# Opening layer norm interleaved batch by batch on the vector engine, and the last batch's FP4 quantisation tail moved from GpSimd to the vector engine

A Trainium2 kernel in raw Bass, reviewed for correctness before it was run.

## The reference

~~~python
import numpy as np
import jax
import jax.numpy as jnp
def _softmax(x, axis=-1):
    return jax.nn.softmax(x, axis=axis)
def _gelu(x):
    return jax.nn.gelu(x, approximate=True)
def _silu(x):
    return jax.nn.silu(x)
def _sigmoid(x):
    return jax.nn.sigmoid(x)
def _layernorm(x, axis=-1, eps=1e-05):
    m = jnp.mean(x, axis=axis, keepdims=True)
    v = jnp.var(x, axis=axis, keepdims=True)
    return (x - m) / jnp.sqrt(v + eps)
def _scatter_add(tgt, idx, src, axis=0):
    return tgt.at[idx].add(src)
def _segment_sum(src, seg, n):
    return jax.ops.segment_sum(src, seg, n)
kernel_name = 'mk_sandwich_d2_jaxref_r8_576b14'
def setup_inputs(seed: int=0):
    np.random.seed(seed)
    _w = jnp.asarray
    def _L0_attn_setup():
        import jax, jax.numpy as jnp
        import numpy as np
        NUM_BLOCKS = 4
        B, S, D = (4, 512, 128)
        A, FF = (128, 512)
        LN_EPS = 1e-06
        def _ln(x, s, b):
            m = jnp.mean(x, axis=-1, keepdims=True)
            v = jnp.mean(jnp.square(x - m), axis=-1, keepdims=True)
            return (x - m) * jax.lax.rsqrt(v + LN_EPS) * s + b
        key = jax.random.key(seed)
        ks = jax.random.split(key, 8)
        w = lambda k, shape: jax.random.normal(k, shape, dtype=jnp.float32) * 0.02
        return {'x': jax.random.normal(ks[0], (B, S, D), dtype=jnp.float32), 'Wq': w(ks[1], (NUM_BLOCKS, D, A)), 'bq': jnp.zeros((NUM_BLOCKS, A), jnp.float32), 'Wk': w(ks[2], (NUM_BLOCKS, D, A)), 'bk': jnp.zeros((NUM_BLOCKS, A), jnp.float32), 'Wv': w(ks[3], (NUM_BLOCKS, D, A)), 'bv': jnp.zeros((NUM_BLOCKS, A), jnp.float32), 'Wo': w(ks[4], (NUM_BLOCKS, A, D)), 'bo': jnp.zeros((NUM_BLOCKS, D), jnp.float32), 'ln1_s': jnp.ones((NUM_BLOCKS, D), jnp.float32), 'ln1_b': jnp.zeros((NUM_BLOCKS, D), jnp.float32), 'W1': w(ks[5], (NUM_BLOCKS, D, FF)), 'b1': jnp.zeros((NUM_BLOCKS, FF), jnp.float32), 'W2': w(ks[6], (NUM_BLOCKS, FF, D)), 'b2': jnp.zeros((NUM_BLOCKS, D), jnp.float32), 'ln2_s': jnp.ones((NUM_BLOCKS, D), jnp.float32), 'ln2_b': jnp.zeros((NUM_BLOCKS, D), jnp.float32)}
    _L0_attn_in = _L0_attn_setup()
    def _L0_ffn_setup():
        import jax, jax.numpy as jnp
        import numpy as np
        B, S, H, F, G = (8, 256, 128, 512, 128)
        EPS = 1e-05
        def _dequant(q, scales, g):
            K, N = q.shape
            w = (q.astype(jnp.float32) - 128.0).reshape(K // g, g, N) * scales[:, None, :]
            return w.reshape(K, N)
        key = jax.random.key(seed)
        ks = jax.random.split(key, 8)
        x = jax.random.normal(ks[0], (B, S, H), dtype=jnp.float32)
        ln_gamma = jnp.ones((H,), jnp.float32)
        ln_beta = jnp.zeros((H,), jnp.float32)
        fc1_q = jax.random.randint(ks[1], (H, F), 0, 32, dtype=jnp.int32)
        fc2_q = jax.random.randint(ks[2], (F, H), 0, 32, dtype=jnp.int32)
        fc1_scales = jax.random.uniform(ks[3], (H // G, F), jnp.float32) * 0.02 + 0.001
        fc2_scales = jax.random.uniform(ks[4], (F // G, H), jnp.float32) * 0.02 + 0.001
        fc1_bias = jax.random.normal(ks[5], (F,), jnp.float32) * 0.02
        fc2_bias = jax.random.normal(ks[6], (H,), jnp.float32) * 0.02
        return {'x': x, 'ln_gamma': ln_gamma, 'ln_beta': ln_beta, 'fc1_q': fc1_q, 'fc1_scales': fc1_scales, 'fc1_bias': fc1_bias, 'fc2_q': fc2_q, 'fc2_scales': fc2_scales, 'fc2_bias': fc2_bias}
    _L0_ffn_in = _L0_ffn_setup()
    def _L1_attn_setup():
        import jax, jax.numpy as jnp
        import numpy as np
        C_EXP = 8.0
        key = jax.random.key(seed)
        k1, k2, k3, k4 = jax.random.split(key, 4)
        B, T, D = (8, 512, 128)
        x = jax.random.normal(k1, (B, T, D), dtype=jnp.float32)
        W_r = jax.random.normal(k2, (D, D), dtype=jnp.float32) * (1.0 / np.sqrt(D))
        W_i = jax.random.normal(k3, (D, D), dtype=jnp.float32) * (1.0 / np.sqrt(D))
        lambd = jax.random.normal(k4, (D,), dtype=jnp.float32)
        return {'x': x, 'W_r': W_r, 'W_i': W_i, 'lambd': lambd}
    _L1_attn_in = _L1_attn_setup()
    def _L1_ffn_setup():
        import jax, jax.numpy as jnp
        import numpy as np
        BLOCK = 16
        _GRID = jnp.array([0.0, 0.5, 1.0, 1.5, 2.0, 3.0, 4.0, 6.0], dtype=jnp.float32)
        _MID = jnp.array([0.25, 0.75, 1.25, 1.75, 2.5, 3.5, 5.0], dtype=jnp.float32)
        def fp4_quant_dequant(x):
            shape = x.shape
            xb = x.reshape(shape[:-1] + (shape[-1] // BLOCK, BLOCK))
            scale = jnp.max(jnp.abs(xb), axis=-1, keepdims=True) / 6.0
            scale = jnp.maximum(scale, jnp.float32(1e-12))
            xn = xb / scale
            idx = jnp.searchsorted(_MID, jnp.abs(xn))
            q = _GRID[idx] * jnp.sign(xn) * scale
            return q.reshape(shape)
        def fp4_linear(x, w):
            xq = fp4_quant_dequant(x)
            wq = fp4_quant_dequant(w)
            return jnp.einsum('bsk,nk->bsn', xq, wq)
        key = jax.random.key(seed)
        k1, k2, k3, k4 = jax.random.split(key, 4)
        H, I = (128, 352)
        x = jax.random.normal(k1, (4, 512, H), dtype=jnp.float32)
        w_gate = jax.random.normal(k2, (I, H), dtype=jnp.float32) * 0.02
        w_up = jax.random.normal(k3, (I, H), dtype=jnp.float32) * 0.02
        w_down = jax.random.normal(k4, (H, I), dtype=jnp.float32) * 0.02
        return {'x': x, 'w_gate': w_gate, 'w_up': w_up, 'w_down': w_down}
    _L1_ffn_in = _L1_ffn_setup()
    _d = {'L0_attn_x': _L0_attn_in['x'], 'L0_attn_Wq': _L0_attn_in['Wq'], 'L0_attn_bq': _L0_attn_in['bq'], 'L0_attn_Wk': _L0_attn_in['Wk'], 'L0_attn_bk': _L0_attn_in['bk'], 'L0_attn_Wv': _L0_attn_in['Wv'], 'L0_attn_bv': _L0_attn_in['bv'], 'L0_attn_Wo': _L0_attn_in['Wo'], 'L0_attn_bo': _L0_attn_in['bo'], 'L0_attn_ln1_s': _L0_attn_in['ln1_s'], 'L0_attn_ln1_b': _L0_attn_in['ln1_b'], 'L0_attn_W1': _L0_attn_in['W1'], 'L0_attn_b1': _L0_attn_in['b1'], 'L0_attn_W2': _L0_attn_in['W2'], 'L0_attn_b2': _L0_attn_in['b2'], 'L0_attn_ln2_s': _L0_attn_in['ln2_s'], 'L0_attn_ln2_b': _L0_attn_in['ln2_b'], 'L0_ffn_ln_gamma': _L0_ffn_in['ln_gamma'], 'L0_ffn_ln_beta': _L0_ffn_in['ln_beta'], 'L0_ffn_fc1_q': _L0_ffn_in['fc1_q'], 'L0_ffn_fc1_scales': _L0_ffn_in['fc1_scales'], 'L0_ffn_fc1_bias': _L0_ffn_in['fc1_bias'], 'L0_ffn_fc2_q': _L0_ffn_in['fc2_q'], 'L0_ffn_fc2_scales': _L0_ffn_in['fc2_scales'], 'L0_ffn_fc2_bias': _L0_ffn_in['fc2_bias'], 'L1_attn_W_r': _L1_attn_in['W_r'], 'L1_attn_W_i': _L1_attn_in['W_i'], 'L1_attn_lambd': _L1_attn_in['lambd'], 'L1_ffn_w_gate': _L1_ffn_in['w_gate'], 'L1_ffn_w_up': _L1_ffn_in['w_up'], 'L1_ffn_w_down': _L1_ffn_in['w_down']}
    _x0 = _d['L0_attn_x']
    _d['L0_attn_x'] = jax.random.normal(jax.random.fold_in(jax.random.key(seed), 1), (8, 512, 128), dtype=_x0.dtype)
    del _x0
    return _d
def reference(L0_attn_x, L0_attn_Wq, L0_attn_bq, L0_attn_Wk, L0_attn_bk, L0_attn_Wv, L0_attn_bv, L0_attn_Wo, L0_attn_bo, L0_attn_ln1_s, L0_attn_ln1_b, L0_attn_W1, L0_attn_b1, L0_attn_W2, L0_attn_b2, L0_attn_ln2_s, L0_attn_ln2_b, L0_ffn_ln_gamma, L0_ffn_ln_beta, L0_ffn_fc1_q, L0_ffn_fc1_scales, L0_ffn_fc1_bias, L0_ffn_fc2_q, L0_ffn_fc2_scales, L0_ffn_fc2_bias, L1_attn_W_r, L1_attn_W_i, L1_attn_lambd, L1_ffn_w_gate, L1_ffn_w_up, L1_ffn_w_down):
    def _L0_attn_ref(x, Wq, bq, Wk, bk, Wv, bv, Wo, bo, ln1_s, ln1_b, W1, b1, W2, b2, ln2_s, ln2_b):
        import jax, jax.numpy as jnp
        import numpy as np
        NUM_BLOCKS = 4
        B, S, D = (4, 512, 128)
        A, FF = (128, 512)
        LN_EPS = 1e-06
        def _ln(x, s, b):
            m = jnp.mean(x, axis=-1, keepdims=True)
            v = jnp.mean(jnp.square(x - m), axis=-1, keepdims=True)
            return (x - m) * jax.lax.rsqrt(v + LN_EPS) * s + b
        for i in range(NUM_BLOCKS):
            residual = x
            q = x @ Wq[i] + bq[i]
            k = x @ Wk[i] + bk[i]
            v = x @ Wv[i] + bv[i]
            Q = jax.nn.elu(q) + 1.0
            K = jax.nn.elu(k) + 1.0
            KV = jnp.einsum('nsh,nsh->nh', K, v, precision='highest')
            Ksum = jnp.sum(K, axis=1)
            Z = 1.0 / (Q * Ksum[:, None, :] + 1e-06)
            V = Q * KV[:, None, :] * Z
            a = jax.nn.gelu(V @ Wo[i] + bo[i])
            a = jax.nn.gelu(a)
            x = _ln(a + residual, ln1_s[i], ln1_b[i])
            residual = x
            h = jax.nn.gelu(x @ W1[i] + b1[i])
            f = jax.nn.gelu(h @ W2[i] + b2[i])
            x = _ln(f + residual, ln2_s[i], ln2_b[i])
        return x
    def _L0_ffn_ref(x, ln_gamma, ln_beta, fc1_q, fc1_scales, fc1_bias, fc2_q, fc2_scales, fc2_bias):
        import jax, jax.numpy as jnp
        import numpy as np
        B, S, H, F, G = (8, 256, 128, 512, 128)
        EPS = 1e-05
        def _dequant(q, scales, g):
            K, N = q.shape
            w = (q.astype(jnp.float32) - 128.0).reshape(K // g, g, N) * scales[:, None, :]
            return w.reshape(K, N)
        residual = x
        mu = jnp.mean(x, axis=-1, keepdims=True)
        var = jnp.mean(jnp.square(x - mu), axis=-1, keepdims=True)
        h = (x - mu) * jax.lax.rsqrt(var + EPS) * ln_gamma + ln_beta
        hf = h.reshape(-1, H)
        w1 = _dequant(fc1_q, fc1_scales, G)
        y = hf @ w1 + fc1_bias
        y = jax.nn.silu(y)
        w2 = _dequant(fc2_q, fc2_scales, G)
        z = y @ w2 + fc2_bias
        return residual + 0.5 * z.reshape(residual.shape)
    def _L1_attn_ref(x, W_r, W_i, lambd):
        import jax, jax.numpy as jnp
        import numpy as np
        C_EXP = 8.0
        r = jax.nn.sigmoid(jnp.einsum('btd,ed->bte', x, W_r))
        i = jax.nn.sigmoid(jnp.einsum('btd,ed->bte', x, W_i))
        log_a = C_EXP * r * jax.nn.log_sigmoid(lambd)
        a = jnp.exp(log_a)
        b = jnp.sqrt(jnp.maximum(1.0 - jnp.exp(2.0 * log_a), 0.0)) * (i * x)
        def combine(c1, c2):
            a1, b1 = c1
            a2, b2 = c2
            return (a1 * a2, a2 * b1 + b2)
        _, h = jax.lax.associative_scan(combine, (a, b), axis=1)
        return h
    def _L1_ffn_ref(x, w_gate, w_up, w_down):
        import jax, jax.numpy as jnp
        import numpy as np
        BLOCK = 16
        _GRID = jnp.array([0.0, 0.5, 1.0, 1.5, 2.0, 3.0, 4.0, 6.0], dtype=jnp.float32)
        _MID = jnp.array([0.25, 0.75, 1.25, 1.75, 2.5, 3.5, 5.0], dtype=jnp.float32)
        def fp4_quant_dequant(x):
            shape = x.shape
            xb = x.reshape(shape[:-1] + (shape[-1] // BLOCK, BLOCK))
            scale = jnp.max(jnp.abs(xb), axis=-1, keepdims=True) / 6.0
            scale = jnp.maximum(scale, jnp.float32(1e-12))
            xn = xb / scale
            idx = jnp.searchsorted(_MID, jnp.abs(xn))
            q = _GRID[idx] * jnp.sign(xn) * scale
            return q.reshape(shape)
        def fp4_linear(x, w):
            xq = fp4_quant_dequant(x)
            wq = fp4_quant_dequant(w)
            return jnp.einsum('bsk,nk->bsn', xq, wq)
        gate = fp4_linear(x, w_gate)
        y = fp4_linear(x, w_up)
        h = jax.nn.silu(gate) * y
        return fp4_linear(h, w_down)
    x = L0_attn_x
    x = x + _layernorm(_L0_attn_ref(_layernorm(x, axis=-1), L0_attn_Wq, L0_attn_bq, L0_attn_Wk, L0_attn_bk, L0_attn_Wv, L0_attn_bv, L0_attn_Wo, L0_attn_bo, L0_attn_ln1_s, L0_attn_ln1_b, L0_attn_W1, L0_attn_b1, L0_attn_W2, L0_attn_b2, L0_attn_ln2_s, L0_attn_ln2_b), axis=-1)
    x = x + _layernorm(_L0_ffn_ref(_layernorm(x, axis=-1), L0_ffn_ln_gamma, L0_ffn_ln_beta, L0_ffn_fc1_q, L0_ffn_fc1_scales, L0_ffn_fc1_bias, L0_ffn_fc2_q, L0_ffn_fc2_scales, L0_ffn_fc2_bias), axis=-1)
    x = x + _layernorm(_L1_attn_ref(_layernorm(x, axis=-1), L1_attn_W_r, L1_attn_W_i, L1_attn_lambd), axis=-1)
    x = x + _layernorm(_L1_ffn_ref(_layernorm(x, axis=-1), L1_ffn_w_gate, L1_ffn_w_up, L1_ffn_w_down), axis=-1)
    return x
_drawn_inputs = setup_inputs
def setup_inputs(seed=0):
    import zlib
    import numpy as np
    out = dict(_drawn_inputs(seed))
    spreads = {'L0_attn_bq': (0.0, 2.0),
     'L0_attn_bk': (0.0, 2.0),
     'L0_attn_bv': (0.0, 0.1),
     'L0_attn_bo': (0.0, 0.1),
     'L0_attn_ln1_s': (1.0, 0.2),
     'L0_attn_ln1_b': (0.0, 0.1),
     'L0_attn_b1': (0.0, 0.1),
     'L0_attn_b2': (0.0, 0.1),
     'L0_attn_ln2_s': (1.0, 0.2),
     'L0_attn_ln2_b': (0.0, 0.1),
     'L0_ffn_ln_gamma': (1.0, 0.2),
     'L0_ffn_ln_beta': (0.0, 0.1)}
    factors = {'L0_attn_Wq': 171.611,
     'L0_attn_Wk': 6.082,
     'L0_attn_Wv': 3.145,
     'L0_ffn_fc1_bias': 4.758,
     'L0_ffn_fc2_bias': 23.225}
    for name, (base, spread) in spreads.items():
        noise = np.random.default_rng([zlib.crc32(name.encode()), seed]).standard_normal(out[name].shape)
        drawn = base * np.exp(spread * noise) if base else spread * noise
        out[name] = jnp.asarray(drawn.astype(out[name].dtype))
    for name, factor in factors.items():
        out[name] = (out[name] * factor).astype(out[name].dtype)
    return out
~~~

## The kernel before

This version passed the check below.

Parts that the change does not touch are left out, as marked.

~~~python
from contextlib import ExitStack
import concourse.bass as bass
from concourse import mybir
ALU = mybir.AluOpType
ACT = mybir.ActivationFunctionType
AX = mybir.AxisListType
F32 = mybir.dt.float32
F32R = mybir.dt.float32r
I32 = mybir.dt.int32
ds = bass.ds
P = 128
NB = 8
S = 512
C = S // P
BLOCKS = 4
FF = 512
K = FF // P
INNER = 352
JW = [128, 128, 96]
QB = 16
XB = P // QB
HB = INNER // QB
EPS_IN, EPS = 1e-6, 1e-5
QSTEPS = 9
A_BQ, A_BK, A_BV, A_COLS = 384, 385, 386, 387
B_W1, B_W2 = P, P + FF
B_BO, B_S1, B_C1, B_B1, B_B2, B_S2, B_C2, B_COLS = 1152, 1153, 1154, 1155, 1159, 1160, 1161, 1162
LN_BLOCKS = NB
PAIRS = NB // 2
LN_FFN = 0
LN_SCAN = LN_FFN + 4 * PAIRS
LN_OUT = NB + 2 * NB * BLOCKS
def sandwich(nc, x, wa, wb, wri, vecs, q1, q2, s1, s2, b2, wgu, wd, out):
    with ExitStack() as ctx:
        def sb(name, shape, dt=F32):
            return ctx.enter_context(nc.sbuf_tensor(name, shape, dt))
        def sem(name):
            return ctx.enter_context(nc.semaphore(name))
# ... lines 39 to 118 left out
        bank = [ctx.enter_context(nc.psum_tensor(f"bank{n}", [P, S], F32)) for n in range(8)]
# ... lines 120 to 136 left out
        def tok(ap):
            return ap.rearrange("p (c d) -> p c d", c=C)
        def row(t, b):
            return t[:, ds(b * S, S)]
        def wait(eng, name, value):
            eng.wait_ge(s[name], value)
            eng.sem_inc(s["waits_passed"], 1)
        def blocked(t, blocks):
            return t[:, 0:blocks * QB].rearrange("p (n e) -> p n e", e=QB)
        def spread(t, blocks):
            return t[:, 0:blocks].unsqueeze(2).broadcast_to([P, blocks, QB])
        block = ctx.enter_context(nc.Block())
        @block.sync
        def _(sp):
            for b in range(NB):
                sp.dma_start(tok(row(res, b)), x[b].rearrange("(c p) d -> p c d", p=P)).then_inc(x_in[b], 16)
                if b == 1:
                    sp.dma_start(wri_sb[:], wri).then_inc(s["wri_in"], 16)
# ... lines 155 to 163 left out
            for n in range(2):
                sp.dma_start(wgu_sb[:, 3 * n:3 * n + 2, :],
                             wgu[n, 0:2 * P].rearrange("(j p) d -> p j d", p=P)).then_inc(s["fp4_in"], 16)
                sp.dma_start(wgu_sb[0:JW[2], 3 * n + 2, :], wgu[n, 2 * P:INNER]).then_inc(s["fp4_in"], 16)
            sp.dma_start(wd_sb[:], wd).then_inc(s["fp4_in"], 16)
            with sp.Fori(1, BLOCKS) as i:
                sp.wait_ge(s["vT_ready"], i * NB)
                sp.dma_start(wa_sb[:], wa[ds(i, 1)].rearrange("o p n -> (o p) n")).then_inc(s["wa_in"], 16)
                sp.wait_ge(s["xT_ready"], i * NB + NB)
                sp.dma_start(wb_sb[:], wb[ds(i, 1)].rearrange("o p n -> (o p) n")).then_inc(s["wb_in"], 16)
            with sp.Fori(0, NB) as b:
                sp.wait_ge(s["o_added"], b + 1)
                sp.dma_start(out[ds(b, 1)].rearrange("o (c p) d -> p (o c) d", p=P),
                             tok(row(res, b))).then_inc(s["out_sent"], 16)
            sp.wait_ge(s["out_sent"], 16 * NB)
        @block.gpsimd
        def _(pool):
# ... lines 181 to 199 left out
            def add_to_res(done, signal, src, b):
                wait(pool, done, b + 1)
                pool.tensor_tensor(row(res, b), row(res, b), src[:], ALU.add).then_inc(s[signal], 1)
            with pool.Fori(0, NB // 2) as it:
                for p in range(2):
# ... lines 205 to 208 left out
            pool.wait_ge(s["w1f_step"], 2)
            pool.tensor_tensor(w1f[:], w1f[:], s1_sb[:], ALU.mult).then_inc(s["w1f_step"], 1)
            pool.tensor_tensor(w2f[:], w2f[:], s2_sb[:], ALU.mult).then_inc(s["w1f_step"], 1)
            pool.tensor_scalar(b2h[:], b2h[:], 0.5, None, ALU.mult).then_inc(s["w1f_step"], 1)
            pool.wait_ge(s["w1f_step"], 5)
            def sum1(t, b, par):
                wait(pool, "g2_done", t + 1)
                pool.tensor_tensor(asum[par][:], attn[par][:], row(xT, b), ALU.add).then_inc(s["sum1_done"], 1)
            def sum2(t, par):
                pool.wait_ge(s["fg_done"], t + 1)
                pool.tensor_tensor(r2[:], fS[:], x1T[par][:], ALU.add).then_inc(s["sum2_done"], 1)
            with pool.Fori(0, BLOCKS) as i:
# ... lines 221 to 224 left out
                pool.wait_ge(s["w1h_ready"], i + 1)
                pool.tensor_tensor(w1l[:], w1, w1h[:].bitcast(F32), ALU.subtract).then_inc(s["w1l_ready"], 1)
                sum1(t0, 0, 0)
                sum1(t0 + 1, 1, 1)
# ... lines 229 to 291 left out
            def minus_mean(m, jx):
                pool.wait_ge(s["prstd_ready"], m + 1)
                pool.tensor_tensor(prs2[:, 1, :], prs[:, 1, :], pmv[:, 1, :, 0], ALU.mult)\
                    .then_inc(s["prs2_step"], 1)
                wait(pool, "prs2_step", jx * 2 + (4 * PAIRS + 1))
                pool.tensor_scalar(prs2[:, 1, :], prs2[:, 1, :], -1.0, None, ALU.mult).then_inc(s["prs2_step"], 1)
            def quant_tail(q, m, t, scale, dst, blocks):
                w = blocks * QB
                pool.wait_ge(s["quant_half"], q + 1)
                pool.tensor_tensor(t[:, 0:w], t[:, 0:w], m[:, 0:w], ALU.subtract)\
                    .then_inc(s["quant_sub"], 1)
                pool.wait_ge(s["quant_sub"], q + 1)
                pool.tensor_tensor(dst, blocked(t, blocks), spread(scale, blocks), ALU.mult)\
                    .then_inc(s["quant_done"], 1)
            def scan_step(j, m, prev=True, body=True):
                if body:
                    inv_std2(m, 0)
                if prev:
                    inv_std2(m + int(body), 1)
                    minus_mean(m + int(body), j - 1)
                if body:
                    for p in range(2):
                        add_to_res("s_normed", "s_added", nrm[p], j * 2 + p)
                if prev:
                    for p in range(2):
                        quant_tail(j * 2 + (p - 2), qmx[p], qtx[p], scl[p], blocked(xh[p], C * XB), C * XB)
            scan_step(0, LN_SCAN, prev=False)
            with pool.Fori(1, PAIRS) as j:
                scan_step(j, j * 2 + (LN_SCAN - 1))
            scan_step(PAIRS, LN_SCAN + 2 * PAIRS - 1, body=False)
            def out_norm(b, par):
                n = b + LN_OUT
                inv_std(n, par, EPS)
                pool.wait_ge(s["rstd_ready"], n + 1)
                pool.tensor_tensor(nmr[:, par, :], rstd[:, par, :], mv[:, par, :, 0], ALU.mult)\
                    .then_inc(s["nmr_step"], 1)
                wait(pool, "nmr_step", b * 2 + 1)
                pool.tensor_scalar(nmr[:, par, :], nmr[:, par, :], -1.0, None, ALU.mult).then_inc(s["nmr_step"], 1)
                add_to_res("o_normed", "o_added", nrm[par], b)
            def fp4_step(b, par, prev=True):
                quant_tail(b + NB, qm[par], qt[par], scl[par], hq[par].rearrange("p c (n e) -> p (c n) e", e=QB),
                           C * HB)
                if prev:
                    out_norm(b - 1, 1 - par)
            fp4_step(0, 0, prev=False)
            with pool.Fori(0, NB // 2 - 1) as j:
                for u in range(2):
                    fp4_step(j * 2 + (1 + u), 1 - u)
            fp4_step(NB - 1, 1)
            out_norm(NB - 1, 1)
        @block.scalar
        def _(act):
            act.wait_ge(s["wri_turned"], 1)
            act.activation(wriT[:].rearrange("p w d -> p (w d)"), bank[0][:, 0:2 * P], ACT.Identity)\
               .then_inc(s["wri_ready"], 1)
            with act.Fori(0, NB // 2) as it:
                for p in range(2):
                    wait(act, "x_turned", it * 2 + p + 1)
                    act.activation(row(xT, it * 2 + p), bank[6 + p][:], ACT.Identity).then_inc(s["xT_ready"], 1)
            act.wait_ge(s["const_ready"], 3)
            act.preload_act_table_set("natural_log_exp_and_others")
            act.wait_ge(s["vec_in"], 16)
            act.activation(lam[:, 0:1], vec_sb[:, 6:7], ACT.Abs).then_inc(s["lam_step"], 1)
            act.wait_ge(s["lam_step"], 1)
            act.activation(lam[:, 1:2], lam[:, 0:1], ACT.Exp, scale=-1.0).then_inc(s["lam_step"], 1)
            act.wait_ge(s["lam_step"], 2)
            act.activation(lam[:, 2:3], lam[:, 1:2], ACT.Ln, bias=1.0).then_inc(s["lam_step"], 1)
            def exps(t0, b, par, now, late):
                if now:
                    act.wait_ge(s["q_done"], t0 + b + 1)
                    act.activation(eQ[par], bank[2 + par][:], ACT.Relu, bias=nbias[:, 0:1], scale=-1.0)\
                       .then_inc(s["qneg_done"], 1)
                    act.wait_ge(s["k_done"], t0 + b + 1)
                    act.activation(eK[par], bank[par][:], ACT.Relu, bias=nbias[:, 1:2], scale=-1.0)\
                       .then_inc(s["kneg_done"], 1)
                    act.wait_ge(s["qneg_done"], t0 + b + 1)
                    act.activation(eQ[par], eQ[par], ACT.Exp, scale=-1.0).then_inc(s["qexp_done"], 1)
                if late:
                    act.wait_ge(s["k_ready"], t0 + b)
                    act.activation(inv[1 - par], Q[1 - par], ACT.Ln, bias=eps_col[:],
                                   scale=ksum[:, 1 - par:2 - par]).then_inc(s["log_done"], 1)
                if now:
                    act.wait_ge(s["kneg_done"], t0 + b + 1)
                    act.activation(eK[par], eK[par], ACT.Exp, scale=-1.0).then_inc(s["kexp_done"], 1)
                if late:
                    act.wait_ge(s["log_done"], t0 + b)
                    act.activation(inv[1 - par], inv[1 - par], ACT.Exp, scale=-1.0)\
                       .then_inc(s["inv_done"], 1)
            def first_exps(i):
                wait(act, "bias_ready", i + 1)
                exps(i * NB, 0, 0, True, False)
            first_exps(0)
            def block_rows(i, nxt=True):
                t0, n0 = i * NB, i * (2 * NB) + LN_BLOCKS
# ... lines 386 to 413 left out
                def scale2(n, b):
                    wait(act, "x_turned", n + 1)
                    act.activation(row(xT, b), bank[7][:], ACT.Identity, bias=wb_sb[:, B_C2:B_C2 + 1],
                                   scale=wb_sb[:, B_S2:B_S2 + 1]).then_inc(s["xT_ready"], 1)
                def step(b, par, ln, prev=True, prev2=True, nxt=True, nxt2=True):
                    if prev:
# ... lines 420 to 451 left out
            act.wait_ge(s["vec_in"], 16)
            act.wait_ge(s["xT_ready"], NB + NB * BLOCKS)
            def renorm(j):
                act.wait_ge(s["prs2_step"], j * 4 + 4)
# ... lines 456 to 467 left out
            def copy_xT(j):
                for p in range(2):
                    wait(act, "e_turned", j * 2 + (p + 1))
                    act.activation(row(xT, j * 2 + p), bank[6 + p][:], ACT.Identity).then_inc(s["xT_ready"], 1)
            def ffn_step(j, nxt, prev2):
                for p in range(2):
# ... lines 474 to 513 left out
            for n in range(2):
                act.activation(wguT[:, n, :], bank[n][:, 0:INNER], ACT.Identity).then_inc(s["wq_ready"], 1)
            act.activation(wdT[:, 0:2, :].rearrange("p j d -> p (j d)"), bank[2][:, 0:2 * P], ACT.Identity)\
               .then_inc(s["wq_ready"], 1)
# ... lines 518 to 527 left out
            def copy_q(j):
                for p in range(2):
                    wait(act, "xq_turned", j * 2 + (p - 1))
                    act.activation(row(xT, j * 2 + (p - 2)), bank[6 + p][:], ACT.Identity).then_inc(s["xq_ready"], 1)
            with act.Fori(1, PAIRS - 1) as j:
                norm_x(j)
                copy_q(j)
            def copy_x(b, par):
                act.activation(hT[par][:], row(xT, b), ACT.Identity).then_inc(s["xh_copied"], 1)
            def gate_silu(b, cs):
                for c in cs:
                    act.wait_ge(s["g_done"], b * C + (c + 1))
                    act.activation(sg[c % 2][:], bank[c % 2][:, 0:INNER], ACT.Silu).then_inc(s["sg_done"], 1)
            def copy_h(b, par):
                for i in range(3):
                    act.wait_ge(s["t_turned"], b * 3 + (i + 1))
                    act.activation(hqT[i][0:JW[i], :], bank[4 + (par + i) % 2][0:JW[i], :], ACT.Identity)\
                       .then_inc(s["t_ready"], 1)
            def out_norm(b, par):
                wait(act, "nmr_step", b * 2 + 2)
                for c in range(C):
                    last = act.activation(nrm[par][:, c * P:(c + 1) * P], bank[6 + par][:, c * P:(c + 1) * P],
                                          ACT.Identity, bias=nmr[:, par, c:c + 1], scale=rstd[:, par, c:c + 1])
                last.then_inc(s["o_normed"], 1)
            def fp4_step(b, par, prev=True, prev2=True, nxt=True, nxt2=True):
                if nxt2:
                    copy_x(b + 2, par)
# ... lines 555 to 581 left out
        def _(pe):
# ... lines 583 to 591 left out
            with pe.Fori(0, NB // 2) as it:
                for p in range(2):
                    pe.wait_ge(s["norm_done"], it * 2 + p + 1)
                    turn(bank[6 + p], xh[p], s["x_turned"])
            def kqv(t0, b, par):
                wait(pe, "qkv_used", t0 + b + 1)
                pe.wait_ge(s["xT_ready"], t0 + b + 1)
                xin = row(xT, b)
                pe.matmul(bank[2 + par][:], wa_sb[:, 0:P], xin, start=True, stop=True).then_inc(s["q_done"], 1)
# ... lines 601 to 607 left out
            def block_rows(i, nxt=True):
# ... lines 609 to 617 left out
                def wo(b):
                    pe.matmul(bank[0][:], wb_sb[:, 0:P], row(vT, b), start=True, stop=True).then_inc(s["wo_done"], 1)
                def in1(t, par):
                    pe.wait_ge(s["sum1_done"], t + 1)
# ... lines 622 to 679 left out
                if nxt:
                    first_kqv(i + 1)
                wait(pe, "xT_ready", t0 + 2 * NB - 1)
                out2(n0 + 2 * NB - 1)
            with pe.Fori(0, BLOCKS - 1) as i:
                block_rows(i)
            block_rows(BLOCKS - 1, nxt=False)
            pe.wait_ge(s["xT_ready"], NB + NB * BLOCKS)
            pe.wait_ge(s["w1f_step"], 5)
            def in_a(j):
# ... lines 690 to 702 left out
            def ffn_step(j, nxt, prev, nxt2, prev2):
# ... lines 704 to 723 left out
                if nxt:
                    if prev2:
                        pe.wait_ge(s["xT_ready"], NB + NB * BLOCKS + 2 * j - 2)
                    out_h(j + 1)
            in_a(0)
# ... lines 729 to 734 left out
            for b in range(NB):
                if b == NB - 2:
                    out_e(PAIRS - 1)
                pe.wait_ge(s["xT_ready"], NB + NB * BLOCKS + b + 1)
                for g in range(2):
                    if b >= 2:
# ... lines 741 to 758 left out
            def in_x(j):
                for p in range(2):
                    pe.wait_ge(s["quant_done"], j * 2 + (p + 1))
                    turn(bank[6 + p], xh[p], s["xq_turned"])
            in_s(0, prev=False)
# ... lines 764 to 767 left out
            def gates(b, par, cs, first=False):
                if 0 in cs:
                    pe.wait_ge(s["xh_copied"], b + 1)
                for c in cs:
                    if not first:
                        pe.wait_ge(s["hb_done"], b * C + (c - 1))
                    for g in range(2):
                        mm = pe.matmul(bank[2 * g + c % 2][:, 0:INNER], hT[par][:, c * P:(c + 1) * P],
                                       wguT[:, g, :], start=True, stop=True)
                    mm.then_inc(s["g_done"], 1)
            def out(b, par):
                pe.wait_ge(s["quant_done"], b + (NB + 1))
                for i in range(3):
                    if i == 2:
# ... lines 782 to 791 left out
                mm.then_inc(s["o_done"], 1)
            def fp4_step(b, par, prev=True, nxt=True, nxt2=True):
                if nxt:
                    gates(b + 1, 1 - par, (2, 3))
# ... lines 796 to 809 left out
            with pe.Fori(1, NB // 2 - 1) as j:
                for u in range(2):
                    fp4_step(j * 2 + u, u)
            fp4_step(NB - 2, 0, nxt2=False)
            fp4_step(NB - 1, 1, nxt=False, nxt2=False)
            fp4_step(NB, 0, nxt=False, nxt2=False)
        @block.vector
        def _(dve):
            for n in range(2):
                dve.memset(credit[:, n:n + 1], 0.0).then_inc(s["qkv_used"], 1)
            def stats(n, slot, src):
                for c in range(C):
                    last = dve.bn_stats(st[:, slot, c, :], src[:, c * P:(c + 1) * P])
# ... lines 823 to 826 left out
                last.then_inc(s["stats_ready"], 1)
            def norm(n, slot, src, dst):
                dve.wait_ge(s["rstd_ready"], n + 1)
                for c in range(C):
                    last = dve.tensor_scalar(dst[:, c * P:(c + 1) * P], src[:, c * P:(c + 1) * P],
                                             mv[:, slot, c, 0:1], rstd[:, slot, c:c + 1], ALU.subtract, ALU.mult)
                last.then_inc(s["norm_done"], 1)
            def stats2(m, g, srcs, ready):
                for p in range(2):
                    if ready:
                        ready(p)
                    for c in range(C):
                        last = dve.bn_stats(pst[:, g, p * C + c, :], srcs[p][:, c * P:(c + 1) * P])
                last.then_inc(s["pstats_read"], 1)
                wait(dve, "pstats_read", m + 1)
                for k in range(2 * C):
                    last = dve.bn_aggr(pmv[:, g, k, :], pst[:, g, k, :])
                last.then_inc(s["pstats_ready"], 1)
            def norm2(g, srcs, dsts, signal):
                for p in range(2):
                    for c in range(C):
                        k = p * C + c
                        last = dve.tensor_scalar(dsts[p][:, c * P:(c + 1) * P], srcs[p][:, c * P:(c + 1) * P],
                                                 pmv[:, g, k, 0:1], prs[:, g, k:k + 1], ALU.subtract, ALU.mult)
                    last.then_inc(s[signal], 1)
            def quant(g, t, src, blocks, free=None, between=None, qm=qm, qt=qt, count="quant_step", per=QSTEPS - 2):
                w = blocks * QB
                step = [0]
                def own(ins):
                    step[0] += 1
                    ins.then_inc(s[count], 1)
                    dve.wait_ge(s[count], g * per + step[0])
                own(dve.tensor_reduce(amax[:, 0:blocks], src, AX.X, ALU.max, apply_absolute_value=True))
                if free:
                    free()
                own(dve.tensor_scalar(scl[t][:, 0:blocks], amax[:, 0:blocks], 1.0 / 6.0, 1e-12, ALU.mult, ALU.max))
                own(dve.reciprocal(sinv[:, 0:blocks], scl[t][:, 0:blocks]))
                own(dve.tensor_scalar(amax[:, 0:blocks], sinv[:, 0:blocks], 1.0 - 2.0 ** -22, None, ALU.mult))
                own(dve.tensor_tensor(blocked(qx, blocks), src, spread(amax, blocks), ALU.mult))
                if between:
                    between()
                own(dve.tensor_scalar(qm[t][:, 0:w].bitcast(I32), qx[:, 0:w].bitcast(I32), 0x7F800000, None,
                                      ALU.bitwise_and))
                own(dve.tensor_scalar(qm[t][:, 0:w], qm[t][:, 0:w], 1.0, 1.5 * 2 ** 22, ALU.max, ALU.mult))
                assert step[0] == QSTEPS - 2
                return dve.tensor_tensor(qt[t][:, 0:w], qx[:, 0:w], qm[t][:, 0:w], ALU.add)
            def quant_weights(g, dst, src, blocks):
                w = blocks * QB
                quant(g, 0, src, blocks, count="wquant_step", per=QSTEPS).then_inc(s["wquant_step"], 1)
                dve.wait_ge(s["wquant_step"], g * QSTEPS + QSTEPS - 1)
                dve.tensor_tensor(qx[:, 0:w], qt[0][:, 0:w], qm[0][:, 0:w], ALU.subtract).then_inc(s["wq_sub"], 1)
                dve.wait_ge(s["wq_sub"], g + 1)
                dve.tensor_tensor(dst, blocked(qx, blocks), spread(scl[0], blocks), ALU.mult)\
                   .then_inc(s["wquant_step"], 1)
            def first_norms(it, later):
                for p in range(2):
                    dve.wait_ge(x_in[it * 2 + p], 16)
                    stats(it * 2 + p, p, row(res, it * 2 + p))
                for p in range(2):
                    if later:
                        dve.wait_ge(s["xT_ready"], it * 2 + (p - 1))
                    norm(it * 2 + p, p, row(res, it * 2 + p), xh[p])
            for it in range(NB // 2):
                first_norms(it, it > 0)
            def biases(i):
                wait(dve, "wa_in", i * 16 + 16)
                dve.tensor_scalar(bias1[:], wa_sb[:, A_BQ:A_BK + 1], 1.0, None, ALU.add)
                dve.tensor_scalar(nbias[:], wa_sb[:, A_BQ:A_BK + 1], -1.0, None, ALU.mult).then_inc(s["bias_ready"], 1)
            biases(0)
            done = [0]
            def lx(ins):
                done[0] += 1
                ins.then_inc(s["lamx_step"], 1)
                dve.wait_ge(s["lamx_step"], done[0])
            dve.wait_ge(s["lam_step"], 3)
            e, ln_u, t3, t4, t5 = (lam[:, n:n + 1] for n in (1, 2, 3, 4, 5))
            lx(dve.tensor_scalar(t3, e, 1.0, -1.0, ALU.add, ALU.add))
            lx(dve.tensor_scalar(t4, t3, 0.0, None, ALU.is_equal))
            lx(dve.tensor_tensor(t3, t3, t4, ALU.add))
            lx(dve.reciprocal(t5, t3))
            lx(dve.scalar_tensor_tensor(out=t4, in0=ln_u, scalar=t5, in1=t4, op0=ALU.mult, op1=ALU.add))
            lx(dve.tensor_tensor(t4, t4, e, ALU.mult))
            lx(dve.scalar_tensor_tensor(out=t5, in0=vec_sb[:, 6:7], scalar=0.0, in1=t4, op0=ALU.min, op1=ALU.subtract))
            lx(dve.tensor_scalar(lam[:, 6:7], t5, 4.0, None, ALU.mult))
            lx(dve.tensor_scalar(lam[:, 7:8], t5, 8.0, None, ALU.mult))
            def block_rows(i, nxt=True):
                t0, n0 = i * NB, i * (2 * NB) + LN_BLOCKS
                wait(dve, "bias_ready", i + 1)
                def attend(b, par, now, late):
                    if now:
                        dve.wait_ge(s["qexp_done"], t0 + b + 1)
                        dve.tensor_scalar(eQ[par], eQ[par], -1.0, 1.0, ALU.add, ALU.add)\
                           .then_inc(s["qround_done"], 1)
                        dve.wait_ge(s["qround_done"], t0 + b + 1)
                        dve.scalar_tensor_tensor(out=Q[par], in0=bank[2 + par][:], scalar=bias1[:, 0:1],
                                                 in1=eQ[par], op0=ALU.add, op1=ALU.max)
                        dve.wait_ge(s["kexp_done"], t0 + b + 1)
                        dve.scalar_tensor_tensor(out=Kf[par], in0=bank[par][:], scalar=bias1[:, 1:2], in1=eK[par],
                                                 op0=ALU.add, op1=ALU.max, accum_out=ksum[:, par:par + 1])\
                           .then_inc(s["k_ready"], 1)
                        dve.wait_ge(s["v_done"], t0 + b + 1)
                        dve.wait_ge(s["k_ready"], t0 + b + 1)
                        dve.scalar_tensor_tensor(out=Kf[par], in0=bank[4 + par][:], scalar=wa_sb[:, A_BV:A_BV + 1],
                                                 in1=Kf[par], op0=ALU.add, op1=ALU.mult,
                                                 accum_out=kv[:, par:par + 1]).then_inc(s["qkv_used"], 1)
                    if late:
                        dve.wait_ge(s["inv_done"], t0 + b)
                        dve.wait_ge(s["qkv_used"], t0 + b + 2)
                        dve.scalar_tensor_tensor(out=row(vT, b - 1), in0=Q[1 - par], scalar=kv[:, 1 - par:2 - par],
                                                 in1=inv[1 - par], op0=ALU.mult, op1=ALU.mult)\
                           .then_inc(s["vT_ready"], 1)
                attend(0, 0, True, False)
# ... lines 939 to 945 left out
                def rest(r, par):
                    dve.wait_ge(s["x1h_ready"], t0 + r + 1)
                    dve.tensor_tensor(x1l[par][:], x1T[par][:], x1h[par][:].bitcast(F32), ALU.subtract)\
                       .then_inc(s["x1l_ready"], 1)
                def first(n, r):
                    turned(n)
                    stats(n, 1, bank[4])
                    norm(n, 1, bank[4], n1)
                    rest(r, r)
                def both(n, r, par, prev=True):
                    turned(n)
                    stats(n, 1, bank[4])
                    if prev:
                        norm(n - 1, 0, bank[6], n2)
# ... lines 960 to 984 left out
            def ffn_step(j, m, nxt=True, prev=True, first=False):
                if prev:
                    for p in range(2):
                        dve.wait_ge(s["z_done"], j * 2 + (p - 1))
                        dve.wait_ge(s["xnb_done"], j * 2 + (p - 1))
                        dve.scalar_tensor_tensor(out=rr[p][:], in0=bank[2 + p][:], scalar=0.5, in1=xnb[p][:],
                                                 op0=ALU.mult, op1=ALU.add).then_inc(s["rr_done"], 1)
                if nxt:
                    if not first:
                        wait(dve, "prs2_step", j * 4 + 2)
                    stats2(m, 0, bank[4:6], lambda p: dve.wait_ge(s["a_turned"], j * 2 + (p + 3)))
                if prev:
                    stats2(m + int(nxt), 1, rr, lambda p: wait(dve, "rr_done", j * 2 + (p - 1)))
                if nxt:
                    dve.wait_ge(s["prstd_ready"], m + 1)
# ... lines 1000 to 1004 left out
                if nxt:
                    stats2(m, 0, rows(j + 1), lambda p: wait(dve, "a_added", j * 2 + (p + 3)))
                if prev:
                    stats2(m + int(nxt), 1, rows(j - 1), lambda p: wait(dve, "d_added", j * 2 + (p - 1)))
                if nxt:
                    if prev:
# ... lines 1011 to 1015 left out
                if prev:
                    wait(dve, "xT_ready", j * 2 + (NB * BLOCKS + NB - 2))
                    wait(dve, "prstd_ready", m + int(nxt) + 1)
                    norm2(1, rows(j - 1), xe, "e_normed")
# ... lines 1020 to 1030 left out
            for b in range(NB):
                dve.wait_ge(s["gates_done"], 2 * b + 2)
                dve.scalar_tensor_tensor(out=row(iT, b), in0=row(iT, b), scalar=1.0, in1=row(xT, b),
                                         op0=ALU.add, op1=ALU.mult).then_inc(s["ix_done"], 1)
                if b:
                    dve.wait_ge(s["decay_done"], 2 * b)
                    dve.tensor_scalar(row(rT, b - 1), row(rT, b - 1), 1.0, None, ALU.min).then_inc(s["e2_done"], 1)
            dve.wait_ge(s["decay_done"], 2 * NB)
            dve.tensor_scalar(row(rT, NB - 1), row(rT, NB - 1), 1.0, None, ALU.min).then_inc(s["e2_done"], 1)
            def scan(j):
                for p in range(2):
                    b = j * 2 + p
                    dve.wait_ge(s["root_done"], b + 1)
                    dve.tensor_tensor(row(rT, b), row(rT, b), row(iT, b), ALU.mult).then_inc(s["drive_done"], 1)
                for p in range(2):
                    b = j * 2 + p
                    dve.wait_ge(s["drive_done"], b + 1)
                    dve.tensor_tensor_scan(cp[p][:], row(vT, b), row(rT, b), 0.0, ALU.mult, ALU.add)\
                       .then_inc(s["scan_done"], 1)
            def quant_rows(q, p, src, blocks, free=None, **to):
                quant(q, p, src, blocks, free, **to).then_inc(s["quant_half"], 1)
            def quant_x(j, p):
                wait(dve, "x_normed", j * 2 + (p - 1))
                quant_rows(j * 2 + (p - 2), p, blocked(xn1[p], C * XB), C * XB, qm=qmx, qt=qtx)
            def x_stats(j, m):
                stats2(m, 1, rows(j - 1), lambda p: wait(dve, "s_added", j * 2 + (p - 1)))
            def scan_step(j, m, prev=True, nxt=True):
                stats2(m, 0, bank[4:6], lambda p: dve.wait_ge(s["s_turned"], j * 2 + (p + 1)))
                if nxt:
                    scan(j + 1)
                if prev:
                    x_stats(j, m + 1)
                wait(dve, "prstd_ready", m + 1)
                norm2(0, bank[4:6], nrm, "s_normed")
                if prev:
                    for p in range(2):
                        quant_x(j, p)
            dve.wait_ge(s["ix_done"], NB)
            scan(0)
            scan_step(0, LN_SCAN, prev=False)
            with dve.Fori(1, PAIRS - 1) as j:
                scan_step(j, j * 2 + (LN_SCAN - 1))
            scan_step(PAIRS - 1, LN_SCAN + 2 * PAIRS - 3, nxt=False)
            def gated(b, par, cs):
                for c in cs:
                    dve.wait_ge(s["sg_done"], b * C + (c + 1))
                    dve.tensor_tensor(hb[par][:, c, :], bank[2 + c % 2][:, 0:INNER], sg[c % 2][:], ALU.mult)\
                       .then_inc(s["hb_done"], 1)
            def out_stats(b, par):
                wait(dve, "o_done", b + 1)
                stats(b + LN_OUT, par, bank[6 + par])
            def fp4_step(b, par, prev=True, nxt=True):
                if nxt:
                    gated(b + 1, 1 - par, (0, 1))
                dve.wait_ge(s["hb_done"], b * C + C)
                quant_rows(b + NB, par, hb[par].rearrange("p c (n e) -> p (c n) e", e=QB), C * HB,
                           free=lambda: dve.wait_ge(s["quant_done"], b + (NB - 1)),
                           between=(lambda: gated(b + 1, 1 - par, (2, 3))) if nxt else None)
                if prev:
                    out_stats(b - 1, 1 - par)
            x_stats(PAIRS, LN_SCAN + 2 * PAIRS - 1)
            gated(0, 0, (0, 1))
            quant_x(PAIRS, 0)
            gated(0, 0, (2, 3))
            quant_x(PAIRS, 1)
            fp4_step(0, 0, prev=False)
            with dve.Fori(0, NB // 2 - 1) as j:
                for u in range(2):
                    fp4_step(j * 2 + (1 + u), 1 - u)
            fp4_step(NB - 1, 1, nxt=False)
            out_stats(NB - 1, 1)
def kernel(**inputs):
    import numpy as np
    import concourse.bacc as bacc
    from concourse.bass_utils import run_bass_kernel_spmd
    a = {k: np.asarray(v) for k, v in inputs.items()}
    cat, col = np.concatenate, lambda v: v[..., None]
    arrays = {
        "x": a["L0_attn_x"],
        "wa": cat([a["L0_attn_Wq"], a["L0_attn_Wk"], a["L0_attn_Wv"],
                   col(a["L0_attn_bq"]), col(a["L0_attn_bk"]), col(a["L0_attn_bv"])], axis=2),
        "wb": cat([a["L0_attn_Wo"], a["L0_attn_W1"],
                   a["L0_attn_W2"].reshape(BLOCKS, K, P, P).transpose(0, 2, 1, 3).reshape(BLOCKS, P, FF),
                   col(a["L0_attn_bo"]), col(a["L0_attn_ln1_s"]), col(a["L0_attn_ln1_b"]),
                   a["L0_attn_b1"].reshape(BLOCKS, K, P).transpose(0, 2, 1),
                   col(a["L0_attn_b2"]), col(a["L0_attn_ln2_s"]), col(a["L0_attn_ln2_b"])], axis=2),
        "wri": np.stack([a["L1_attn_W_r"], a["L1_attn_W_i"]], axis=1),
        "vecs": cat([col(a["L0_ffn_ln_gamma"]), col(a["L0_ffn_ln_beta"]),
                     a["L0_ffn_fc1_bias"].reshape(K, P).transpose(1, 0), col(a["L1_attn_lambd"])], axis=1),
        "q1": a["L0_ffn_fc1_q"],
        "q2": a["L0_ffn_fc2_q"],
        "s1": a["L0_ffn_fc1_scales"].reshape(FF),
        "s2": a["L0_ffn_fc2_scales"].reshape(K * P),
        "b2": a["L0_ffn_fc2_bias"],
        "wgu": np.stack([a["L1_ffn_w_gate"], a["L1_ffn_w_up"]]),
        "wd": a["L1_ffn_w_down"],
    }
    nc = bacc.Bacc("TRN2", target_bir_lowering=False, num_devices=1)
    feeds, args = {}, []
    for name, v in arrays.items():
        v = np.ascontiguousarray(v)
        feeds[f"in_{name}"] = v
        args.append(nc.dram_tensor(f"in_{name}", v.shape, mybir.dt.from_np(v.dtype), kind="ExternalInput").ap())
    args.append(nc.dram_tensor("out_x", (NB, S, P), F32, kind="ExternalOutput").ap())
    sandwich(nc, *args)
    return run_bass_kernel_spmd(nc, [feeds], core_ids=[0]).results[0]["out_x"]
~~~

## The change

The opening norms now run as a one-batch software pipeline. The vector engine takes the statistics of batch b+1 before it normalises batch b, so GpSimd's inverse standard deviation is hidden. In the last FP4 step the vector engine has no further gating work, so it performs the closing subtract and scale itself instead of handing them to the slower GpSimd. GpSimd then goes straight to the last two output norms, and the semaphore totals stay as they were.

~~~diff
--- before.py
+++ after.py
@@ -336,9 +336,9 @@
             fp4_step(0, 0, prev=False)
             with pool.Fori(0, NB // 2 - 1) as j:
                 for u in range(2):
                     fp4_step(j * 2 + (1 + u), 1 - u)
-            fp4_step(NB - 1, 1)
+            out_norm(NB - 2, 0)
             out_norm(NB - 1, 1)
         @block.scalar
         def _(act):
             act.wait_ge(s["wri_turned"], 1)
@@ -877,18 +877,18 @@
                 dve.tensor_tensor(qx[:, 0:w], qt[0][:, 0:w], qm[0][:, 0:w], ALU.subtract).then_inc(s["wq_sub"], 1)
                 dve.wait_ge(s["wq_sub"], g + 1)
                 dve.tensor_tensor(dst, blocked(qx, blocks), spread(scl[0], blocks), ALU.mult)\
                    .then_inc(s["wquant_step"], 1)
-            def first_norms(it, later):
-                for p in range(2):
-                    dve.wait_ge(x_in[it * 2 + p], 16)
-                    stats(it * 2 + p, p, row(res, it * 2 + p))
-                for p in range(2):
-                    if later:
-                        dve.wait_ge(s["xT_ready"], it * 2 + (p - 1))
-                    norm(it * 2 + p, p, row(res, it * 2 + p), xh[p])
-            for it in range(NB // 2):
-                first_norms(it, it > 0)
+            def first_stats(b):
+                dve.wait_ge(x_in[b], 16)
+                stats(b, b % 2, row(res, b))
+            first_stats(0)
+            for b in range(NB):
+                if b < NB - 1:
+                    first_stats(b + 1)
+                if b >= 2:
+                    dve.wait_ge(s["xT_ready"], b - 1)
+                norm(b, b % 2, row(res, b), xh[b % 2])
             def biases(i):
                 wait(dve, "wa_in", i * 16 + 16)
                 dve.tensor_scalar(bias1[:], wa_sb[:, A_BQ:A_BK + 1], 1.0, None, ALU.add)
                 dve.tensor_scalar(nbias[:], wa_sb[:, A_BQ:A_BK + 1], -1.0, None, ALU.mult).then_inc(s["bias_ready"], 1)
@@ -1096,9 +1096,19 @@
             fp4_step(0, 0, prev=False)
             with dve.Fori(0, NB // 2 - 1) as j:
                 for u in range(2):
                     fp4_step(j * 2 + (1 + u), 1 - u)
-            fp4_step(NB - 1, 1, nxt=False)
+            b, w = NB - 1, C * INNER
+            dve.wait_ge(s["hb_done"], b * C + C)
+            quant_rows(b + NB, 1, hb[1].rearrange("p c (n e) -> p (c n) e", e=QB), C * HB,
+                       free=lambda: dve.wait_ge(s["quant_done"], b + (NB - 1)))
+            dve.wait_ge(s["quant_half"], NB + b + 1)
+            dve.tensor_tensor(qt[1][:, 0:w], qt[1][:, 0:w], qm[1][:, 0:w], ALU.subtract).then_inc(s["quant_sub"], 1)
+            dve.wait_ge(s["quant_done"], NB + b)
+            dve.wait_ge(s["quant_sub"], NB + b + 1)
+            dve.tensor_tensor(hq[1].rearrange("p c (n e) -> p (c n) e", e=QB), blocked(qt[1], C * HB),
+                              spread(scl[1], C * HB), ALU.mult).then_inc(s["quant_done"], 1)
+            out_stats(NB - 2, 0)
             out_stats(NB - 1, 1)
 def kernel(**inputs):
     import numpy as np
     import concourse.bacc as bacc
~~~

## The check

The check is the build for the chip, then a run in the instruction-level simulator with its race detector on. The run must end, and the outputs must be finite and agree with the reference within bounds. The ways it can end:

A. it passes
B. a data race: two accesses to the same memory (SBUF, PSUM or DRAM) that nothing orders, a PSUM bank conflict among them
C. a semaphore race: a wait that different increments can meet, or an increment or clear that is not ordered with a wait and can change what the wait sees
D. deadlock or hang: instructions wait on each other for ever, whether the build finds the cycle, the simulator stops, or the run times out
E. NaN or inf turns up in an output or on the way
F. wrong values: finite, but they differ from the reference by more than the check allows
G. a read of memory that was never written or still holds another tile's data, or an access out of bounds
H. the build refuses the kernel: no space, an operand or instruction that the hardware rules do not allow, or a check of the builder such as low-precision accumulation
I. the chip stops the program with an error

## The review, before the run

**Opening norms.**
- The order is now stats(0), stats(1), norm(0), stats(2), norm(1), and so on. `stats(b + 1)` reuses slot (b+1)%2 after `norm(b - 1)`. That norm waited for `rstd_ready` >= b, so GpSimd's read of `mv` is over.
- GpSimd rewrites `rstd` only after the next `stats_ready`. The vector engine raises that after the older norm in its queue, and the old order relied on the same thing.
- `xh[b % 2]` is guarded by `dve.wait_ge(s["xT_ready"], b - 1)`. This equals the old `it * 2 + (p - 1)`: 1 for b=2, 2 for b=3. It also covers banks 6 and 7.
- The counts of `stats_ready` and `norm_done` are unchanged, and the last op is still norm(7). No cycle appears. Safe.

**Final tail: buffers** (b=7, q=15).
- `qm[1]`, `qt[1]` and `scl[1]` were last read by GpSimd at q=13. `free` waits for `quant_done` >= 14. Safe.
- `hq[1]` was last read by PE for batch 5. `out_stats(5, 1)` in the last loop trip waited for `o_done` >= 6. Safe.
- The in-place subtract follows the add through `quant_half` >= 16, which only the vector engine raises. Safe.
- Width is C*INNER = 1408 = 88*16, and the arithmetic matches GpSimd's version. Safe.

**Final tail: progress.** GpSimd's loop covers b=1..6, so it gives 15 increments each of `quant_sub` and `quant_done`. The vector engine adds the sixteenth of each. PE's out(7) gets its 16. The tail's wait for `quant_done` >= 15 depends on GpSimd's q=14 multiply, which does not wait on the tail. `out_norm(NB - 2, 0)` and `out_norm(NB - 1, 1)` follow the two `out_stats`. No deadlock.

**`quant_done` with two writers.** The vector engine increments it only after `dve.wait_ge(s["quant_done"], NB + b)`, so all 15 GpSimd increments come first. PE's wait for 15 is therefore always met by GpSimd's fifteenth.

**`quant_sub` with two writers: the least trusted place.** At q=14 GpSimd runs its subtract, raises `quant_sub` to 15, then does `pool.wait_ge(s["quant_sub"], q + 1)`, that is >= 15, before its multiply reads `qt[0]`. The new subtract on the vector engine also carries `.then_inc(s["quant_sub"], 1)`. Its wait for `quant_done` >= 15, which would order it after GpSimd's q=14 work, stands after that instruction.

What the vector engine knows of GpSimd when it issues that subtract:
- `free` gives `quant_done` >= 14, which is q=13 only.
- `hb_done` >= 32 comes from `gated(7, ..., (2, 3))`. That ran as `between` inside quant(14), before `quant_half` reached 15, so before GpSimd could even start its q=14 subtract.
- `out_stats(5)` waits for `o_done` >= 6. PE's out(5) needs `quant_done` >= 14, not 15.
- `quant_step` and `quant_half` are the vector engine's own.

Nothing orders the vector engine's increment after GpSimd's fifteenth increment or after GpSimd's wait for 15. Fourteen GpSimd increments plus the vector engine's one also make 15. That wait can then pass while GpSimd's q=14 subtract is still writing `qt[0]`. The Trainium skill's GPSIMD page says consecutive Pool instructions are not a barrier between its cores, so the wait is needed.

In simulated time GpSimd probably wins. The vector engine has batch 5's statistics and several 1408-element passes to run first, so the numbers are likely right. A race detector that follows semaphore ordering should still object, since before the change only GpSimd raised this semaphore. Placing the `quant_done` wait ahead of the subtract, or using a separate semaphore, would close it.

The same flaw could be reported as a data race on `qt[0]`, but the semaphore is the direct object.

A 0.17, B 0.06, C 0.72, D 0.02, E 0.00, F 0.01, G 0.01, H 0.01, I 0.00

Forecast: C.

## The result

The version failed with a semaphore race.

~~~text
SemaphoreRace: DVE (I-5785) increments semaphore 191:quant_sub from 15 to 16 and is not ordered after Pool (I-712)'s wait for it >= 15, which can be met by Pool (I-710) (incremented it to 15) and also by this update: on hardware the wait may pass after either.
~~~

## The repair

A later version passed the same check. Against the failing version:

~~~diff
--- before.py
+++ after.py
@@ -1095,21 +1095,21 @@
             quant_x(PAIRS, 1)
             fp4_step(0, 0, prev=False)
             with dve.Fori(0, NB // 2 - 1) as j:
                 for u in range(2):
                     fp4_step(j * 2 + (1 + u), 1 - u)
             b, w = NB - 1, C * INNER
             dve.wait_ge(s["hb_done"], b * C + C)
             quant_rows(b + NB, 1, hb[1].rearrange("p c (n e) -> p (c n) e", e=QB), C * HB,
                        free=lambda: dve.wait_ge(s["quant_done"], b + (NB - 1)))
+            dve.wait_ge(s["quant_done"], NB + b)
             dve.wait_ge(s["quant_half"], NB + b + 1)
             dve.tensor_tensor(qt[1][:, 0:w], qt[1][:, 0:w], qm[1][:, 0:w], ALU.subtract).then_inc(s["quant_sub"], 1)
-            dve.wait_ge(s["quant_done"], NB + b)
             dve.wait_ge(s["quant_sub"], NB + b + 1)
             dve.tensor_tensor(hq[1].rearrange("p c (n e) -> p (c n) e", e=QB), blocked(qt[1], C * HB),
                               spread(scl[1], C * HB), ALU.mult).then_inc(s["quant_done"], 1)
             out_stats(NB - 2, 0)
             out_stats(NB - 1, 1)
 def kernel(**inputs):
     import numpy as np
     import concourse.bacc as bacc
     from concourse.bass_utils import run_bass_kernel_spmd
~~~

## Why

The fault is the place of two lines in the vector engine's new tail. The subtract for the last batch carries `.then_inc(s["quant_sub"], 1)`. The line `dve.wait_ge(s["quant_done"], NB + b)` stands after it.

Before the change only GpSimd raised `quant_sub`. Its `quant_tail` raises it once per q and then runs `pool.wait_ge(s["quant_sub"], q + 1)` before the multiply. With one writer, only the increment for that q could complete that wait.

After the change the totals still add up. GpSimd supplies q = 0 to 7 from the scan steps, q = 8 from `fp4_step(0, 0, prev=False)` and q = 9 to 14 from the loop, which is 15 increments. The vector engine supplies the sixteenth for b = 7, q = 15.

The wait the tool names is for `>= 15`, so q = 14 and b = 6. That is the GpSimd loop's last trip, j = 2 and u = 1, where `j * 2 + (1 + u)` is 6. In that trip GpSimd raises the semaphore to 15 (I-710) and then waits for 15 (I-712).

When the vector engine issues its subtract, nothing it has passed comes after that wait:
- `free` gives `quant_done` >= 14, so GpSimd has finished q = 13 only.
- `quant_half` and the steps inside `quant` are raised by the vector engine itself.
- `hb_done` >= 32 was reached inside the quantisation of q = 14, before `quant_half` became 15.
- `out_stats(5, 1)`, which ended the loop's last trip, waits for `o_done` >= 6. PE's `out` for batch 5 starts from `quant_done` >= 14.

So 14 GpSimd increments and the vector engine's one also make 15, and GpSimd's wait could pass on the wrong one. In the simulated run the usual order held: the message has the vector engine moving the count "from 15 to 16", after GpSimd's own. The detector objected because that order rested on timing alone.

The repair moves `dve.wait_ge(s["quant_done"], NB + b)` in front of the subtract. The fifteenth `quant_done` is raised by GpSimd's multiply for q = 14. That multiply follows `pool.wait_ge(s["quant_sub"], q + 1)` on the same engine, so the vector engine's increment now comes after that wait has passed.

This is a cure and does not merely silence the check. The second way of reaching 15 is gone. The moved wait still precedes the vector engine's `quant_done` increment, so PE's waits stay safe too. It adds no cycle, because GpSimd's q = 14 work needs nothing from the tail.

The waits for `quant_half` and `quant_sub` in the tail did not change. The rewritten opening norms and GpSimd's `out_norm(NB - 2, 0)` have nothing to do with the fault, since the passing version keeps both.

The evidence does not settle how large the timing margin was, whether the failing version's numbers would have been right, or what the earlier wait costs in time.

## On a chip

Harm on a chip is possible but not shown: if the vector engine's increment came before GpSimd's fifteenth, GpSimd's multiply for batch 6 would lose the wait that protects its read of `qt[0]`, and a stale read would put unsubtracted values into `hq[0]`. The Trainium skill's "GPSIMD Engine Reference" warns of stale reads where a different core wrote the partitions, while in this elementwise pair each core reads its own, so the page does not settle whether a wait that passed early would do damage. The possible second meeting of the wait rests on the code and the tool message; no chip run is shown.

## The review in hindsight

The forecast was right and named the semaphore, the value 15, the step q = 14 and the repair. The deciding step was to list what the vector engine knows of GpSimd when it issues the subtract, and to find that `free` gives `quant_done` >= 14 and no more. Checking `quant_done` and `quant_sub` separately as semaphores that had gained a second writer also helped: the first was guarded by a wait ahead of its increment and the second was not.

One argument was stretched. The review cited the rule that consecutive Pool instructions are not a barrier between cores and concluded "so the wait is needed". That rule concerns partitions written by a different core. GpSimd's subtract and multiply work on the same partitions of `qt[0]`, so the page does not prove a stale read here. The forecast did not need that step, because the detector objects to the ambiguous wait whether or not data would be damaged.

## What to carry to other kernels

When work moves from one engine to another, list every semaphore that gains a second incrementing engine. A correct final total is not enough: for each earlier wait on that semaphore, show that the new increment comes after the wait has passed, or after all the increments that the wait counts, as with `quant_done` here. For the first, look for a signal raised after that wait in the waiting engine's program order, and check that the new engine, before its own increment, waits directly or through other engines for a value that cannot be reached without that signal.
